# A change to a kernel

A Trainium2 kernel in raw Bass. Each change is traced through the code before it is run; then its result is given, and at the end why.

## The kernel

This version passes the check below. Parts that the changes do not touch are left out, as marked.

~~~python
from contextlib import ExitStack
import numpy as np
import concourse.bass as bass
from concourse import mybir
F32 = mybir.dt.float32
F32R = mybir.dt.float32r
BF16 = mybir.dt.bfloat16
I32 = mybir.dt.int32
U32 = mybir.dt.uint32
ALU = mybir.AluOpType
ACT = mybir.ActivationFunctionType
AX = mybir.AxisListType
MAGIC = 1.5 * 2.0**23
LN_EPS = 1e-5
XATTN_EPS = 1e-6
QUANT_FLOOR = 1e-5
PATCH_CLIP = 65536.0
def need(eng, sem, count):
    if isinstance(count, int) and count <= 0:
        return
    eng.wait_ge(sem, count)
def chain(eng, sem, count):
    done = [0]
    def link(ins, wait=need):
        done[0] += 1
        ins.then_inc(sem, 1)
        wait(eng, sem, count + done[0])
    return link
def build(nc, a, out):
    B, S, D = a["x"].shape
    J, C = a["ctx_2048"].shape[1:]
    INNER = a["L0_xattn_Wq"].shape[1]
    DH = a["L0_xattn_null_kv"].shape[1]
    H = INNER // DH
    F = a["L0_ffn_w1"].shape[0]
    E = a["L1_ffn_Wg"].shape[1]
    FF = a["L1_ffn_W1"].shape[2]
    assert S == 128 and D == 128 and C == 256 and DH == 64 and B % 4 == 0
    GB = 4
    NG = B // GB
    QH = H // 4
    JN = J + 1
    CC = C // 128
    FC = F // 128
    FFC = FF // 128
    SCALE = DH**-0.5
    CAP = B * S + 128
    TILES = 2 * B * S // 128 + E
    PADS = 2 * E
    DX = D + 1
    POWERS = 12
    CT_LAST = 4 * (NG - 2) + 3 + 8 + 1
# ... lines 53 to 57 left out
    with ctx:
        def sb(name, shape, dtype=F32):
            return ctx.enter_context(nc.sbuf_tensor(name, shape, dtype))
        def sem(name):
            return ctx.enter_context(nc.semaphore(name))
        x_res = sb("x_res", [128, B, D])
        G = sb("G", [128, 2, GB, H, JN])
# ... lines 65 to 76 left out
        before = sb("before", [128, 128], BF16)
        ones_bf = sb("ones_bf", [128, 128], BF16)
        ident = sb("ident", [128, 128])
# ... lines 80 to 108 left out
        V = sb("V", [JN, 2, H, DH + 1])
# ... lines 110 to 153 left out
        row_f = sb("row_f", [128, 2])
        row_out = sb("row_out", [128, 4, 1], U32)
        pad_row = sb("pad_row", [1, E], I32)
        tile_no = sb("tile_no", [1, TILES])
        tile_at = sb("tile_at", [1, 2, TILES], I32)
        n_rows = sb("n_rows", [1, 4, E])
        best_all = sb("best_all", [128, B, 2])
        at_all = sb("at_all", [128, B, 2])
        flat = G[:, :, :, :, :].rearrange("p a b h j -> p (a b h j)")
        taken = [0]
        def part(n):
            taken[0] += n
            assert taken[0] <= 2 * GB * H * JN
            return flat[:, taken[0] - n:taken[0]]
        wq = part(INNER)
        wk = part(CC * INNER).rearrange("p (c n) -> p c n", c=CC)
        wqT = part(INNER).rearrange("p (h d) -> p h d", d=D)
        wkT = part(CC * INNER).rearrange("p (h c) -> p h c", c=C)
        w1 = part(FC * D).rearrange("p (c d) -> p c d", c=FC)
        w2 = part(F)
        wtap = part(FC * 3 * D).rearrange("p (c t d) -> p c t d", c=FC, t=3)
        w_in = part(D)
        w2t = part(F // 2).bitcast(BF16)
        eW1 = flat[:, 0:E * FF].rearrange("p (e f) -> p e f", e=E)
        b2r = flat[:, 2 * E * FF:2 * E * FF + E * D].rearrange("p (e d) -> p e d", e=E)
        eW2 = flat[:, E * FF:2 * E * FF].rearrange("p (e c d) -> p e c d", e=E, c=FFC)
        wv = ffn[:, :, :].rearrange("p (c a) n -> p c (a n)", c=CC)
        eq = attnT[:, :, :, :].rearrange("p a c s -> p (a c s)")[:, 0:16 * J].bitcast(BF16).rearrange(
            "p (t j) -> p t j", t=32)
        at_most = ffn[0:1, :, :].rearrange("p a n -> p (a n)")[:, 0:TILES * E].rearrange("p (t e) -> p t e", e=E)
        at_most_n = ffn[0:1, :, :].rearrange("p a n -> p (a n)")[:, TILES * E:2 * TILES * E].rearrange("p (t e) -> p t e", e=E)
        tile_f = ffn[0:1, :, :].rearrange("p a n -> p (a n)")[:, 2 * TILES * E:2 * TILES * E + 6 * TILES].rearrange("p (i t) -> p i t", i=6)
        len_i = sb("len_i", [128, J], I32)
        len_f = sb("len_f", [128, J])
        len_sum = sb("len_sum", [128, J])
        len_wrap = sb("len_wrap", [128, J])
        token_no = sb("token_no", [128, 32])
        edge = sb("edge", [128, 32])
        edges = sb("edges", [B, S])
        edge_sum = sb("edge_sum", [B, S])
        zero_row = sb("zero_row", [128, 128])
        plug = sb("plug", [B, S], BF16)
        with ExitStack() as first:
            def weights(name, shape):
                return first.enter_context(nc.sbuf_tensor(name, shape, F32R))
            A_hi = weights("A_hi", [128, CC, H, D])
            A_lo = weights("A_lo", [128, CC, H, D])
            wv_hi = weights("wv_hi", [128, CC, INNER])
        eb1 = sb("eb1", [128, E, FF])
        xt = sb("xt", [128, 4, DX])
        xtT = sb("xtT", [128, 2, 128])
        hb = sb("hb", [128, 2, FF])
        hbT = sb("hbT", [128, 2, FFC, 128])
        ye = sb("ye", [128, 4, D])
        pads = sb("pads", [128, PADS, DX])
        yg = pads[:, :, :].rearrange("p t d -> p (t d)")[:, 0:4 * GB * D].rearrange("p (i b k d) -> p i b k d", i=2, b=GB, k=2)
        bank = [ctx.enter_context(nc.psum_tensor(f"bank{i}", [128, 512], F32)) for i in range(8)]
        SC, PT, AV, YH, GC, VO, T1, T2 = bank
        edge_d = nc.dram_tensor("edge_d", (B, S), F32, kind="Internal").ap()
        xe_d = nc.dram_tensor("xe_d", (E * CAP + 128 * E, DX), F32, kind="Internal").ap()
        ye_d = nc.dram_tensor("ye_d", (2 * B * S + 128 * PADS, D), F32, kind="Internal").ap()
        plug_d = nc.dram_tensor("plug_d", (B, S), BF16, kind="Internal").ap()
        ld_names = ["wq", "wk", "x0", "x1", "wv", "wout", "len", "small", "row", "edge", "plug_st", "plug", "moe"]
        ld = {n: sem(f"loaded_{n}") for n in ld_names}
        ld_rows = [sem(f"loaded_rows{i}") for i in range(2)]
        ld_patch = [sem(f"loaded_patch{i}") for i in range(2)]
        prep_pe = sem("prep_pe")
# ... lines 221 to 227 left out
        wsum_ready = sem("wsum_ready")
        wtap_ready = sem("wtap_ready")
        w2t_ready = sem("w2t_ready")
        gates_ready = sem("gates_ready")
        shift_ready = sem("shift_ready")
        main_ready = sem("main_ready")
        names = """s_done pT_done av_done oT_done G_done V_done xT_done conv_done qT_done w2_done hT_done
            T3_done L1_done T4_done gate_done dep_done cT_done y_done
            exp_ready oT_ready pT_ready G_ready xThi_ready T3_ready cThi_ready hT_ready tanh_ready qT_ready xsT_ready
            norm_ready sub_ready V_ready h1_ready h3_ready xTlo_ready cTlo_ready pick_ready conv_ready z_ready
            xq_ready x3_ready x4_ready xs_ready hp_ready dep_ready gate_taken y_taken x2_ready
            st1 st2 st3 st4 sty stc rs1 rs2 rs3 rs4 rsy rsc q_ready xb_ready cv_ready
            c_soft c_norm c_y c_st c_h2 c_conv c_gate c_pool1 c_pool2 c_pool3 c_pool4 c_pooly c_poolc
            g_exp stored c_moe moe_sum mask_ready pos_done pos_taken row_ready so_far_ready c_row
            scattered0 scattered1 n_done rows_known tiles_known padded xt_in0 xt_in1 xt_in2 xt_in3 xT_out xT_in
            h_out hb_in hbT_out hbT_in y_out ye_in ye_st0 ye_st1 ye_st2 ye_st3 pads_ready id_ready out_id got0 got1""".split()
        m = {n: sem(n) for n in names}
        raw_sem = [sem(f"raw_{n}") for n in ("y", "x", "x2", "x3", "x4", "c")]
        def valid(b, n=B):
            return not isinstance(b, int) or 0 <= b < n
        def apart(eng, sem, count):
            if isinstance(count, int) and count <= 0:
                return
            if not isinstance(count, int):
                at = counts[eng.engine]
                eng.reg_mov(at, count)
                count = at
            eng.wait_ge(main_ready, 1)
            eng.wait_ge(sem, count)
        def pad_experts(eng, experts):
            eng.wait_ge(m["rows_known"], 1)
            for e in experts:
                at = eng.value_load(pad_row[0:1, e:e + 1], min_val=0, max_val=E * CAP - 128)
                eng.dma_start(xe_d[bass.ds(at, 128), :], pads[:, e, :]).then_inc(m["padded"], 16)
        def expert(eng, i, j):
            at = tile_at[0:1, 1, i:i + 1] if isinstance(i, int) else tile_at[0:1, 1, bass.ds(i, 1)]
            e = eng.value_load(at, min_val=0, max_val=E - 1)
            eng.reg_mov(experts[eng.engine][j % 4], e)
            return e
        def expert_before(eng, j):
            return eng.snap(experts[eng.engine][(j - 2) % 4], min_val=0, max_val=E - 1)
        def G_banks(g):
            return (GC, SC, PT, AV) if isinstance(g, int) and g < 0 else (GC,)
        def upto(n, last):
            return min(n, last) if isinstance(n, int) else n
        def back(b, q, k, d):
            return b + (q - d) // 4, (q - d) % 4, (k + (q - d) // 4) % 4
        def program(eng, slot):
            def group(g):
                for j in range(16):
                    slot(g, j // 4, j % 4, 4 * g + j // 4, 16 * g + j)
            for g in (-2, -1, 0, 1):
                group(g)
            with eng.Fori(2, NG - 1) as g:
                group(g)
            for g in (NG - 1, NG):
                group(g)
# ... lines 285 to 288 left out
        SMALL = 17
        LEN_LOADS = 4
        NULL_LOADS = 4
        @block.sync
        def _(sp):
# ... lines 294 to 304 left out
            for dst, src in (
                (tap_gain[:, :, :], a["L0_ffn_conv_w"].rearrange("(c p) o t -> p c (o t)", p=128)),
                (gates[:, 0:2], a["g_xattn"].partition_broadcast(128)),
                (gates[:, 2:4], a["g_ffn"].partition_broadcast(128)),
                (w_in, a["L1_xattn_W_in"]),
                (g_res[:, :], a["L1_xattn_g_res"].rearrange("(p o) -> p o", o=1)),
                (ln_gain[:, :], a["L0_xattn_ln_scale"].partition_broadcast(128)),
                (ln_shift[:, :], a["L0_xattn_ln_bias"].partition_broadcast(128)),
                (w_gate[:, :], a["L1_ffn_Wg"]),
                (conv_b[:, :], a["L0_ffn_conv_b"].partition_broadcast(128)),
                (b_in[:, :], a["L1_xattn_b_in"].partition_broadcast(J)),
                (g_init[:, :], a["L1_xattn_g_init"][0:D].partition_broadcast(J)),
            ):
                sp.dma_start(dst, src).then_inc(ld["small"], 16)
# ... lines 319 to 329 left out
            sp.dma_start(plug_d, plug[:, :]).then_inc(ld["plug_st"], 16)
            sp.wait_ge(ld["plug_st"], 16)
            sp.dma_start(plug_rows[:, :, :], plug_d.partition_broadcast(J)).then_inc(ld["plug"], 16)
            def slot(g, k, q, b, s):
                if q == 0:
                    if not isinstance(b, int) or 0 <= b + 9 < CT_LAST:
                        need(sp, m["cT_done"], b + 8)
                        sp.dma_start(rows[:, (k + 1) % 2, :], a["ctx_2048"][(b + 9) % B]).then_inc(ld_rows[(k + 1) % 2], 16)
                    if valid(b - 1):
                        need(sp, m["hp_ready"], b - 2)
                        sp.dma_start(patch[:, (k + 1) % 2, :], a["ctx_2048"][b - 1]).then_inc(ld_patch[(k + 1) % 2], 16)
            program(sp, slot)
            for i in range(2):
                sp.wait_ge(ld_rows[i], 16 * ((CT_LAST + 2 - i) // 2))
            sp.wait_ge(m["s_done"], 4 * B)
            sp.dma_start(eW1, a["L1_ffn_W1"].rearrange("e p f -> p e f")).then_inc(ld["moe"], 16)
            sp.dma_start(eW2, a["L1_ffn_W2"].rearrange("e (c p) d -> p e c d", p=128)).then_inc(ld["moe"], 16)
            sp.dma_start(b2r, a["L1_ffn_b2"].partition_broadcast(128)).then_inc(ld["moe"], 16)
            sp.wait_ge(m["G_done"], 16 * NG)
            sp.dma_start(eb1[:, :, :], a["L1_ffn_b1"].partition_broadcast(128)).then_inc(ld["moe"], 16)
            sp.wait_ge(m["pads_ready"], 2)
            sp.dma_start(xe_d[E * CAP:E * CAP + 128 * E, :].rearrange("(t p) d -> p t d", p=128), pads[:, E:PADS, :])\
                .then_inc(m["padded"], 16)
            pad_experts(sp, range(0, E // 2))
            for i in range(2):
                sp.wait_ge(m[f"scattered{i}"], 16 * B)
            sp.wait_ge(m["tiles_known"], 1)
            sp.wait_ge(m["padded"], 16 * (E + 1))
            def load_tile(u, j):
                at = sp.value_load(tile_at[0:1, 0, bass.ds(4 * u + j, 1)], min_val=0, max_val=E * CAP + 128 * (E - 1))
                sp.dma_start(xt[:, j, :], xe_d[bass.ds(at, 128), :]).then_inc(m[f"xt_in{j}"], 16)
            for j in range(4):
                load_tile(0, j)
            with sp.Fori(1, TILES // 4) as u:
                for j in range(4):
                    sp.wait_ge(m["xT_out"], 4 * u - 3 + j)
                    sp.wait_ge(m["out_id"], 4 * u - 3 + j)
                    load_tile(u, j)
            out_v = out.rearrange("(t b) s d -> t s b d", b=GB)
            with sp.Fori(0, NG) as t:
                sp.wait_ge(m["moe_sum"], 2 * GB * (t + 1))
                sp.dma_start(out_v[t], x_res[:, bass.ds(GB * t, GB), :]).then_inc(m["stored"], 16)
            sp.wait_ge(m["stored"], 16 * NG)
        @block.gpsimd
        def _(pool):
            pool.memset(nullk[:, :], 0.0).then_inc(prep_pool, 1)
            pool.memset(V[:, :, :, :], 1.0).then_inc(prep_pool, 1)
            pool.memset(ident[:, :], 0.0).then_inc(prep_pool, 1)
            pool.memset(ones[:, :], 1.0).then_inc(prep_pool, 1)
            pool.memset(half[:, :], -0.5).then_inc(prep_pool, 1)
# ... lines 380 to 384 left out
            step = chain(pool, prep_pool, 9)
            step(pool.affine_select(out=ident[:, :], in_=ident[:, :], compare_op=ALU.not_equal, fill=1.0, base=0,
                                    pattern=[[-1, 128]], channel_multiplier=1))
            for i in range(4):
# ... lines 389 to 410 left out
            def rstd(b, var, root, ready, sem_c, src, eps, stat):
                apart(pool, stat, b + 1)
                step = chain(pool, sem_c, b)
                step(pool.tensor_scalar(var[:, :], src, eps, None, ALU.add))
                pool.tensor_tensor(root[:, :], var[:, :], half[0:root.shape[0], :], ALU.pow).then_inc(ready, 1)
            def slot(g, k, q, b, s):
                if isinstance(b, int) and b == B + 1 and q == 0:
                    pool.wait_ge(m["V_done"], 4 * B)
                    pool.wait_ge(m["G_done"], 16 * NG)
                    pool.memset(pads[:, :, :], 0.0).then_inc(m["pads_ready"], 1)
                    pool.wait_ge(m["pads_ready"], 1)
                    pool.iota(pads[:, :, D], pattern=[[128, PADS]], base=2 * B * S, channel_multiplier=1,
                              allow_small_or_imprecise_dtypes=True).then_inc(m["pads_ready"], 1)
                if q == 0:
                    if valid(b - 2):
# ... lines 426 to 474 left out
            def put(u, j):
                i = 4 * u + j
                apart(pool, m["ye_in"], i + 1)
                apart(pool, m["out_id"], i + 1)
                pool.indirect_dma_start(ye_d, bass.IndirectOffsetOnAxis(ap=row_out[:, j, :], axis=0), ye[:, j, :], None)\
                    .then_inc(m[f"ye_st{j}"], 16)
            for j in range(4):
                put(0, j)
# ... lines 483 to 485 left out
            for j in range(4):
                pool.wait_ge(m[f"ye_st{j}"], 16 * (TILES // 4))
        JOBS = 21
        A_JOBS = range(6, 14)
        TAP_JOBS = range(17, 20)
        def a_job(n):
            r = (n - 6) % 4
            return (n - 6) // 4, 8 * (r // 2) + r % 2
        def low_parts(n):
            return sum(j in A_JOBS or j in TAP_JOBS for j in range(n))
        @block.tensor
        def _(pe):
# ... lines 498 to 547 left out
            def split3(o, w_hi, w_lo, x_hi, x_lo, first, last):
                pe.matmul(o, w_lo, x_hi, start=first, stop=False)
                pe.matmul(o, w_hi, x_lo, start=False, stop=False)
                return pe.matmul(o, w_hi, x_hi, start=False, stop=last)
            def slot(g, k, q, b, s):
                if q == 3 and valid(b - 4):
# ... lines 554 to 556 left out
                    pe.matmul(AV[:, 264:264 + E], before[:, :], mask[:, :], start=True, stop=False)
                    pe.matmul(AV[:, 264:264 + E], ones_bf[:, :], so_far[:, :], start=False, stop=True).then_inc(m["pos_done"], 1)
                if valid(s - 2, 4 * B):
                    t = s - 2
# ... lines 561 to 572 left out
                if valid(b):
# ... lines 574 to 576 left out
                    pe.matmul(SC[:, 0:QH * JN], hT[:, k % 2, :],
                              G[:, g % 2, k, QH * q:QH * q + QH, :].rearrange("p h j -> p (h j)"),
                              start=True, stop=True).then_inc(m["s_done"], 1)
                if valid(b + 1):
                    need(pe, m["cv_ready"], 2 * (b + 2))
# ... lines 582 to 588 left out
                if q == 1 and valid(b - 4):
                    need(pe, m["xs_ready"], b - 3)
                    need(pe, m["x4_ready"], b - 3)
                    pe.transpose(T2[:, 0:S], xs[:, k % 2, 0, 0:D], ident[:, :]).then_inc(m["T4_done"], 1)
                if q == 1 and valid(b - 3):
                    need(pe, m["qT_ready"], b - 2)
# ... lines 595 to 597 left out
                if q == 2 and valid(b - 2):
                    need(pe, m["xq_ready"], b - 1)
                    need(pe, m["x3_ready"], b - 2)
                    pe.transpose(T1[:, 0:S], xq[:, :], ident[:, :]).then_inc(m["xT_done"], 1)
                if q == 3:
                    if valid(b - 3):
# ... lines 604 to 606 left out
                        pe.matmul(T2[:, 0:D], h3T[:, :], w_inT[:, :], start=True, stop=False)
                        pe.matmul(T2[:, 0:D], pick[:, :], dep[:, :], start=False, stop=True).then_inc(m["L1_done"], 1)
                    if valid(b - 2):
                        need(pe, m["hp_ready"], b - 1)
                        need(pe, m["conv_ready"], b - 1)
                        pe.matmul(T1[0:J, 0:D], scanT[:, :], hp[:, :], start=True, stop=True).then_inc(m["dep_done"], 1)
                if valid(s - 1, 4 * B):
                    t = s - 1
# ... lines 615 to 620 left out
                if valid(g + 1, NG):
# ... lines 622 to 627 left out
                    for c in range(CC):
                        mm = split3(to[:, 0:GB * J], A_hi[:, c, h, :], A_lo[:, c, h, :],
                                    ctxT_hi[:, (g + 1) % 2, c, :], ctxT_lo[:, (g + 1) % 2, c, :], c == 0, c == CC - 1)
                    mm.then_inc(m["G_done"], 1)
                if q == 0 and valid(b - 3):
                    need(pe, m["q_ready"], b - 2)
# ... lines 634 to 637 left out
                if q == 1:
                    if valid(b - 4):
                        need(pe, m["xsT_ready"], b - 3)
                        pe.matmul(T2[:, 0:E], xsT[:, :], w_gate[:, :], start=True, stop=True).then_inc(m["gate_done"], 1)
                    if not isinstance(b, int) or 0 <= b + 8 < CT_LAST:
                        need(pe, ld_rows[k % 2], 16 * (2 * g + (k + 8) // 2 + 1))
# ... lines 644 to 650 left out
                if q == 2:
                    if valid(b + 1):
# ... lines 653 to 655 left out
                        need(pe, m["y_taken"], b - 1)
                        pe.transpose(YH[:, 0:S], h1[:, :], ident[:, :]).then_inc(m["hT_done"], 1)
                    if valid(b - 2):
                        need(pe, m["xThi_ready"], b - 1)
# ... lines 660 to 664 left out
                    if valid(b - 3):
                        need(pe, m["h3_ready"], b - 2)
                        need(pe, m["gate_taken"], b - 3)
                        pe.transpose(T2[:, 0:S], h3[:, :], ident[:, :]).then_inc(m["T3_done"], 1)
                if q == 3 and valid(b - 1):
                    need(pe, m["oT_ready"], 4 * b)
# ... lines 671 to 674 left out
                                       start=(i == 0), stop=(i == INNER // 128 - 1))
                    mm.then_inc(m["y_done"], 1)
                if valid(s - 3, 4 * B):
                    t = s - 3
                    bt, qt, kt = back(b, q, k, 3)
                    need(pe, m["norm_ready"], t + 1)
                    need(pe, m["oT_ready"], t)
                    need(pe, m["V_ready"], upto(s + 5, 4 * B))
                    for i in range(2):
                        mm = pe.transpose(VO[:, 256 + 128 * i:384 + 128 * i], attn[:, qt % 2, 128 * i:128 * i + 128], ident[:, :])
                    mm.then_inc(m["oT_done"], 1)
            program(pe, slot)
            pe.wait_ge(m["so_far_ready"], B)
            pe.wait_ge(m["pos_taken"], B)
            pe.matmul(AV[:, 264:264 + E], ones_bf[:, :], so_far[:, :], start=True, stop=True).then_inc(m["n_done"], 1)
            pe.wait_ge(ld["moe"], 64)
            pe.wait_ge(m["tiles_known"], 1)
            def transpose_rows(i, j):
                pe.wait_ge(m[f"xt_in{j % 4}"], 4 * (i - j % 4) + 16)
                need(pe, m["xT_in"], i - 1)
                pe.transpose(bank[j % 2][:, 0:128], xt[:, j % 4, 0:D], ident[:, :]).then_inc(m["xT_out"], 1)
            def tile(i, j, n=TILES):
                if valid(i, n):
                    e = expert(pe, i, j)
                    pe.wait_ge(m["xT_in"], i + 1)
                    need(pe, m["hb_in"], i - 1)
                    pe.matmul(bank[2 + j % 2][:, :], xtT[:, j % 2, :], eW1[:, e, :], start=True, stop=True)\
                        .then_inc(m["h_out"], 1)
                if valid(i + 1, n):
                    transpose_rows(i + 1, j + 1)
                if valid(i - 2, n):
                    w = eW2[:, expert_before(pe, j), :, :]
                    pe.wait_ge(m["hbT_in"], i - 1)
                    need(pe, m["ye_in"], i - 3)
                    for c in range(FFC):
                        mm = pe.matmul(bank[6 + j % 2][:, 0:D], hbT[:, j % 2, c, :], w[:, c, :], start=(c == 0), stop=(c == FFC - 1))
                    mm.then_inc(m["y_out"], 1)
                if valid(i - 1, n):
                    pe.wait_ge(m["hb_in"], i)
                    need(pe, m["hbT_in"], i - 2)
                    for c in range(FFC):
                        mm = pe.transpose(bank[4 + (j + 1) % 2][:, 128 * c:128 * c + 128], hb[:, (j + 1) % 2, 128 * c:128 * c + 128], ident[:, :])
                    mm.then_inc(m["hbT_out"], 1)
            transpose_rows(0, 0)
            for j in range(4):
                tile(j, j)
            with pe.Fori(1, TILES // 4 - 1) as u:
                for j in range(4):
                    tile(4 * u + j, j)
            for j in range(6):
                tile(TILES - 4 + j, j)
        @block.scalar
        def _(act):
            for i in range(LEN_LOADS):
                act.dma_start(len_i[B * i:B * i + B, :], a["mask_BxS2_if0"]).then_inc(ld["len"], 16)
            act.dma_start(w1, a["L0_ffn_w1"].rearrange("(c p) d -> p c d", p=128)).then_inc(ld["small"], 16)
            act.dma_start(w2, a["L0_ffn_w2"]).then_inc(ld["small"], 16)
            for n in range(JOBS):
                b8 = bank[n % 8]
                act.wait_ge(prep_pe, n + 1)
                if n < 2:
                    ins = act.activation(wqT[:, 4 * n:4 * n + 4, :].rearrange("p h d -> p (h d)"), b8[:, :], ACT.Copy, scale=SCALE)
                elif n < 6:
                    ins = act.activation(wkT[:, 2 * (n - 2):2 * (n - 2) + 2, :].rearrange("p h c -> p (h c)"), b8[:, :], ACT.Copy)
                elif n < 14:
                    c, h0 = a_job(n)
                    ins = act.activation(A_hi[:, c, h0:h0 + 7:2, :], b8[:, :].rearrange("p (h d) -> p h d", h=4), ACT.Copy)
                elif n == 14:
                    ins = act.activation(gnull[:, :], b8[:, 0:H], ACT.Copy)
                elif n == 15:
                    ins = act.activation(wmean[:, :], b8[:, 0:2], ACT.Copy, scale=1.0 / (F * D))
                elif n == 16:
                    ins = act.activation(w_inT[:, :], b8[:, 0:128], ACT.Copy, scale=g_res[:, :])
                elif n < 20:
                    ins = act.activation(tap_hi[:, n - 17, :], b8[:, :], ACT.Copy)
                else:
                    ins = act.activation(w2q[:, :, :].rearrange("p c d -> p (c d)"), b8[:, 0:256].bitcast(BF16), ACT.Copy)
                ins.then_inc(prep_act, 1)
                if n == 13:
                    act.wait_ge(ld["wv"], 16)
# ... lines 755 to 758 left out
            def slot(g, k, q, b, s):
# ... lines 760 to 791 left out
                if valid(s - 1, 4 * B):
# ... lines 793 to 796 left out
                    act.activation(probsT[:, qt % 2, :, :].rearrange("p h s -> p (h s)"), PT[0:JN, :], ACT.Copy)\
                        .then_inc(m["pT_ready"], 1)
                if valid(g + 1, NG):
                    h = 4 * k + q
                    n = 16 * (g + 1) + h
                    need(act, m["G_done"], n + 1)
                    need(act, m["s_done"], 16 * g)
                    act.activation(G[:, (g + 1) % 2, :, h, 0:J], G_banks(g)[h % len(G_banks(g))][:, 0:GB * J].rearrange("p (b j) -> p b j", b=GB), ACT.Copy)\
                        .then_inc(m["G_ready"], 1)
                if q == 0 and valid(b - 3):
                    need(act, m["qT_done"], b - 2)
                    need(act, m["w2_done"], b - 3)
                    act.activation(q3T[:, :, :].rearrange("p c s -> p (c s)"), T1[:, 0:256].bitcast(BF16), ACT.Copy)\
                        .then_inc(m["qT_ready"], 1)
                if q == 1 and (not isinstance(b, int) or 0 <= b + 8 < CT_LAST):
                    need(act, m["cT_done"], b + 9)
                    need(act, m["G_done"], 16 * (g + 1))
                    need(act, m["cv_ready"], upto(2 * (b + 1), 2 * B))
                    act.activation(ctxT_hi[:, g % 2, :, k * J:k * J + J], YH[:, 0:CC * J].rearrange("p (c j) -> p c j", c=CC), ACT.Copy)\
# ... lines 816 to 820 left out
                        act.activation(hT[:, (k + 1) % 2, :], YH[:, 0:S], ACT.Copy).then_inc(m["hT_ready"], 1)
                    if valid(b - 3):
                        need(act, m["T3_done"], b - 2)
                        need(act, m["L1_done"], b - 3)
                        act.activation(h3T[:, :], T2[:, 0:S], ACT.Copy).then_inc(m["T3_ready"], 1)
            program(act, slot)
            act.wait_ge(m["c_moe"], 1)
            act.activation(gp[:, 1, :], gp[:, 0, :], ACT.Exp).then_inc(m["g_exp"], 1)
            act.wait_ge(m["pads_ready"], 2)
            pad_experts(act, range(E // 2, E))
            def tile(i, j, n=TILES):
                if valid(i, n):
                    act.wait_ge(m["xT_out"], i + 1)
                    need(act, m["h_out"], i - 1)
                    act.activation(xtT[:, j % 2, :], bank[j % 2][:, 0:128], ACT.Copy).then_inc(m["xT_in"], 1)
                if valid(i - 2, n):
                    act.wait_ge(m["hbT_out"], i - 1)
                    need(act, m["y_out"], i - 3)
                    act.activation(hbT[:, j % 2, :, :].rearrange("p c t -> p (c t)"), bank[4 + j % 2][:, :], ACT.Relu)\
                        .then_inc(m["hbT_in"], 1)
            for j in range(4):
                tile(j, j)
            with act.Fori(1, TILES // 4) as u:
                for j in range(4):
                    tile(4 * u + j, j)
            for j in range(2):
                tile(TILES + j, j)
            for j in range(4):
                act.wait_ge(m[f"ye_st{j}"], 16 * (TILES // 4))
            y_v = ye_d[0:2 * B * S, :].rearrange("(t b p k) d -> t p b k d", b=GB, p=S, k=2)
            for i in range(2):
                act.dma_start(yg[:, i, :, :, :], y_v[i]).then_inc(m[f"got{i}"], 16)
            with act.Fori(1, NG // 2) as u:
                for i in range(2):
                    act.wait_ge(m["moe_sum"], 2 * GB * (2 * u + i - 1))
                    act.dma_start(yg[:, i, :, :, :], y_v[2 * u + i]).then_inc(m[f"got{i}"], 16)
        @block.vector
        def _(dve):
            step = chain(dve, prep_chain, 0)
            dve.wait_ge(ld["len"], 16 * LEN_LOADS)
            dve.wait_ge(prep_pool, 16)
            step(dve.tensor_scalar(len_f[:, :], len_i[:, :], PATCH_CLIP, -PATCH_CLIP, ALU.min, ALU.max))
# ... lines 863 to 869 left out
            dve.wait_ge(ld["small"], 16 * SMALL)
            dve.tensor_reduce(wsum[:, 0:1], w1, AX.XY, ALU.add, apply_absolute_value=True).then_inc(wsum_ready, 1)
            dve.tensor_reduce(wsum[:, 1:2], w2, AX.X, ALU.add, apply_absolute_value=True).then_inc(wsum_ready, 1)
            for n in A_JOBS:
                c, h0 = a_job(n)
                dve.wait_ge(prep_act, n + 1)
                dve.tensor_tensor(A_lo[:, c, h0:h0 + 7:2, :], bank[n % 8][:, :].rearrange("p (h d) -> p h d", h=4),
                                  A_hi[:, c, h0:h0 + 7:2, :].bitcast(F32), ALU.subtract).then_inc(prep_dve, 1)
            dve.wait_ge(ld["row"], 16)
# ... lines 879 to 903 left out
            for i in range(2):
                ins = dve.tensor_copy(G[:, i, :, :, J], gnull[:, :].unsqueeze(1).broadcast_to([128, GB, H]))
            ins.then_inc(main_ready, 1)
            dve.wait_ge(ld["x0"], 16)
            dve.wait_ge(ld["x1"], 16)
            dve.wait_ge(ld["plug"], 16)
            dve.wait_ge(prep_pool, 17)
            def stats(b, src, raw, ready, written=None):
                if written:
                    apart(dve, written, b + 1)
                dve.bn_stats(raw[:, :], src).then_inc(ready, 1)
            def moments(b, raw, mv, ready, done):
                apart(dve, ready, b + 1)
                dve.bn_aggr(mv[:, :], raw[:, :]).then_inc(done, 1)
            def norm_by(dst, src, mv, root):
                return dve.tensor_scalar(dst, src, mv[:, 0:1], root[:, 0:1], ALU.subtract, ALU.mult)
            def slot(g, k, q, b, s):
# ... lines 921 to 948 left out
                if q == 0:
# ... lines 950 to 969 left out
                    if valid(b - 4):
                        dve.tensor_copy(xs[:, k % 2, :, D], result_row[:, b - 4, :]).then_inc(m["id_ready"], 1)
                    if valid(b - 2):
                        stats(b - 2, x_res[:, b - 2, :], raw2, raw_sem[2], m["x2_ready"])
# ... lines 974 to 1086 left out
            n = [0]
            def row(ins):
                n[0] += 1
                ins.then_inc(m["c_moe"], 1)
                dve.wait_ge(m["c_moe"], n[0])
            row(dve.tensor_tensor(gp[:, 0, :], best_all[:, :, 1], best_all[:, :, 0], ALU.subtract))
# ... lines 1093 to 1100 left out
            dve.wait_ge(m["q_ready"], B)
            dve.wait_ge(m["G_done"], 16 * NG)
            dve.wait_ge(m["V_done"], 4 * B)
            no_of = tile_no[:, :].unsqueeze(2).broadcast_to([1, TILES, E])
            row(dve.tensor_tensor(at_most, n_rows[0:1, 3, :].unsqueeze(1).broadcast_to([1, TILES, E]), no_of, ALU.is_le))
            row(dve.tensor_reduce(tile_f[:, 0, :], at_most, AX.X, ALU.add))
            row(dve.tensor_tensor(at_most_n, at_most, n_rows[0:1, 2, :].unsqueeze(1).broadcast_to([1, TILES, E]), ALU.mult))
            row(dve.tensor_reduce(tile_f[:, 1, :], at_most_n, AX.X, ALU.add))
            row(dve.tensor_tensor(tile_f[:, 2, :], tile_no[:, :], tile_f[:, 1, :], ALU.subtract))
            row(dve.tensor_scalar(tile_f[:, 3, :], tile_f[:, 0, :], float(CAP), None, ALU.mult))
            row(dve.scalar_tensor_tensor(tile_f[:, 4, :], tile_f[:, 2, :], 128.0, tile_f[:, 3, :], ALU.mult, ALU.add))
            row(dve.tensor_copy(tile_at[:, 0, :], tile_f[:, 4, :]))
            dve.tensor_scalar(tile_at[:, 1, :], tile_f[:, 0, :], float(E - 1), None, ALU.min).then_inc(m["tiles_known"], 1)
            dve.wait_ge(m["tiles_known"], 1)
            dve.wait_ge(m["g_exp"], 1)
            row(dve.tensor_scalar(gp[:, 2, :], gp[:, 1, :], 1.0, None, ALU.add))
            row(dve.reciprocal(gp[:, 3, :], gp[:, 2, :]))
            row(dve.tensor_scalar(gp[:, 3, :], gp[:, 3, :], gates[:, 3:4], None, ALU.mult))
            row(dve.tensor_tensor(gp[:, 4, :], gp[:, 1, :], gp[:, 3, :], ALU.mult))
            dve.wait_ge(ld["moe"], 64)
            def tile(i, j, n=TILES):
                if valid(i, n):
                    e = expert(dve, i, j)
                    dve.wait_ge(m["h_out"], i + 1)
                    need(dve, m["hbT_out"], i - 1)
                    dve.tensor_tensor(hb[:, j % 2, :], bank[2 + j % 2][:, :], eb1[:, e, :], ALU.add).then_inc(m["hb_in"], 1)
                    need(dve, m[f"ye_st{j % 4}"], 4 * (i - j % 4))
                    dve.tensor_copy(row_out[:, j % 4, :], xt[:, j % 4, D:DX]).then_inc(m["out_id"], 1)
                if valid(i - 2, n):
                    e = expert_before(dve, j)
                    dve.wait_ge(m["y_out"], i - 1)
                    if not isinstance(i, int) or i >= 6:
                        dve.wait_ge(m[f"ye_st{(j + 2) % 4}"], 4 * (i - 2 - (j + 2) % 4) if isinstance(i, int) else 4 * (i - j) + (-16 + 16 * (j // 2)))
                    dve.tensor_tensor(ye[:, (j + 2) % 4, :], bank[6 + j % 2][:, 0:D], b2r[:, e, :], ALU.add).then_inc(m["ye_in"], 1)
            for j in range(8):
                tile(j, j)
            with dve.Fori(2, TILES // 4) as u:
                for j in range(4):
                    tile(4 * u + j, j)
            for j in range(2):
                tile(TILES + j, j)
            def add(u, i):
                t = 2 * u + i
                dve.wait_ge(m[f"got{i}"], 16 * (u + 1))
                for kk in range(2):
                    for jb in range(GB):
                        x_at = x_res[:, GB * t + jb, :]
                        dve.scalar_tensor_tensor(x_at, yg[:, i, jb, kk, :], gp[:, 3 + kk, bass.ds(GB * t + jb, 1)],
                                                 x_at, ALU.mult, ALU.add).then_inc(m["moe_sum"], 1)
                    dve.wait_ge(m["moe_sum"], 2 * GB * t + GB * (kk + 1))
            with dve.Fori(0, NG // 2) as u:
                for i in range(2):
                    add(u, i)
_INS = ["x", "ctx_2048", "mask_BxS2_if0", "g_xattn", "g_ffn", "L0_xattn_Wq", "L0_xattn_Wkv", "L0_xattn_null_kv",
        "L0_xattn_Wout", "L0_xattn_ln_scale", "L0_xattn_ln_bias", "L0_ffn_w1", "L0_ffn_conv_w", "L0_ffn_conv_b",
        "L0_ffn_w2", "L1_xattn_W_in", "L1_xattn_b_in", "L1_xattn_g_res", "L1_xattn_g_init", "L1_ffn_Wg", "L1_ffn_W1",
        "L1_ffn_b1", "L1_ffn_W2", "L1_ffn_b2"]
def kernel(**inputs):
    import concourse.bacc as bacc
    from concourse.bass_utils import run_bass_kernel_spmd
    nc = bacc.Bacc("TRN2", target_bir_lowering=False, num_devices=1)
    arrays, handles = {}, {}
    for name in _INS:
        arr = np.ascontiguousarray(inputs[name])
        arrays[name] = arr
        handles[name] = nc.dram_tensor(name, arr.shape, mybir.dt.from_np(arr.dtype), kind="ExternalInput").ap()
    out = nc.dram_tensor("out", arrays["x"].shape, F32, kind="ExternalOutput").ap()
# ... lines 1168 to 1171 left out
~~~

## The check

Each version is built for the chip and then run in the instruction-level simulator with its race detector on. The run must end, and the outputs must be finite and agree with the reference within bounds. A version can fail by a data race, a semaphore race, a deadlock, NaN or inf, wrong values, a read of memory that it has not written, or a refusal by the build. The simulator fills memory that was never written with NaN and refuses most reads of bytes that still belong to an earlier tile. The race detector takes semaphore waits and drains, with what follows from them, as order. Queue order serves between TensorE's matmuls and transposes, except in the row-tile case below; on another engine it does not order a compute instruction's write after an earlier compute instruction's read, whatever the distance. It also counts as data races, when nothing orders them, two engines on one PSUM bank and 32-partition quadrant, reads included; two matmuls from different row tiles of one tiling mode into one bank and quadrant; and two Pool instructions in which different Q7 cores both read or both write the same 16 partitions, the cores being counted from each operand's start partition. A wait on an engine's compute instruction covers its earlier compute instructions. Most reads of SBUF or PSUM bytes last written under another tensor's name are refused, padding included.

## Change 1, to the kernel above

~~~diff
--- before.py
+++ after.py
@@ -174,9 +174,9 @@
         wtap = part(FC * 3 * D).rearrange("p (c t d) -> p c t d", c=FC, t=3)
         w_in = part(D)
         w2t = part(F // 2).bitcast(BF16)
-        eW1 = flat[:, 0:E * FF].rearrange("p (e f) -> p e f", e=E)
-        b2r = flat[:, 2 * E * FF:2 * E * FF + E * D].rearrange("p (e d) -> p e d", e=E)
-        eW2 = flat[:, E * FF:2 * E * FF].rearrange("p (e c d) -> p e c d", e=E, c=FFC)
+        eW1 = flat[:, 0:E * (FF + FFC)].rearrange("p (e f) -> p e f", e=E)
+        b2r = flat[:, E * (2 * FF + FFC):E * (2 * FF + FFC + D)].rearrange("p (e d) -> p e d", e=E)
+        eW2 = flat[:, E * (FF + FFC):E * (2 * FF + FFC)].rearrange("p (e c d) -> p e c d", e=E, c=FFC)
         wv = ffn[:, :, :].rearrange("p (c a) n -> p c (a n)", c=CC)
         eq = attnT[:, :, :, :].rearrange("p a c s -> p (a c s)")[:, 0:16 * J].bitcast(BF16).rearrange(
             "p (t j) -> p t j", t=32)
@@ -199,10 +199,9 @@
             A_hi = weights("A_hi", [128, CC, H, D])
             A_lo = weights("A_lo", [128, CC, H, D])
             wv_hi = weights("wv_hi", [128, CC, INNER])
-        eb1 = sb("eb1", [128, E, FF])
+        w1_now = sb("w1_now", [128, 2, FF + FFC])
         xt = sb("xt", [128, 4, DX])
         xtT = sb("xtT", [128, 2, 128])
-        hb = sb("hb", [128, 2, FF])
         hbT = sb("hbT", [128, 2, FFC, 128])
         ye = sb("ye", [128, 4, D])
         pads = sb("pads", [128, PADS, DX])
@@ -240,7 +239,7 @@
             c_soft c_norm c_y c_st c_h2 c_conv c_gate c_pool1 c_pool2 c_pool3 c_pool4 c_pooly c_poolc
             g_exp stored c_moe moe_sum mask_ready pos_done pos_taken row_ready so_far_ready c_row
             scattered0 scattered1 n_done rows_known tiles_known padded xt_in0 xt_in1 xt_in2 xt_in3 xT_out xT_in
-            h_out hb_in hbT_out hbT_in y_out ye_in ye_st0 ye_st1 ye_st2 ye_st3 pads_ready id_ready out_id got0 got1""".split()
+            h_out w1_in hbT_in y_out ye_in ye_st0 ye_st1 ye_st2 ye_st3 pads_ready id_ready out_id got0 got1""".split()
         m = {n: sem(n) for n in names}
         raw_sem = [sem(f"raw_{n}") for n in ("y", "x", "x2", "x3", "x4", "c")]
         def valid(b, n=B):
@@ -342,11 +341,12 @@
             for i in range(2):
                 sp.wait_ge(ld_rows[i], 16 * ((CT_LAST + 2 - i) // 2))
             sp.wait_ge(m["s_done"], 4 * B)
-            sp.dma_start(eW1, a["L1_ffn_W1"].rearrange("e p f -> p e f")).then_inc(ld["moe"], 16)
+            sp.dma_start(eW1[:, :, 0:FF], a["L1_ffn_W1"].rearrange("e p f -> p e f")).then_inc(ld["moe"], 16)
             sp.dma_start(eW2, a["L1_ffn_W2"].rearrange("e (c p) d -> p e c d", p=128)).then_inc(ld["moe"], 16)
             sp.dma_start(b2r, a["L1_ffn_b2"].partition_broadcast(128)).then_inc(ld["moe"], 16)
-            sp.wait_ge(m["G_done"], 16 * NG)
-            sp.dma_start(eb1[:, :, :], a["L1_ffn_b1"].partition_broadcast(128)).then_inc(ld["moe"], 16)
+            for e in range(E):
+                sp.dma_start(eW1[:, e, FF:FF + FFC], a["L1_ffn_b1"][e].rearrange("(c p) -> p c", p=128),
+                             allow_slow_non_contiguous=True).then_inc(ld["moe"], 16)
             sp.wait_ge(m["pads_ready"], 2)
             sp.dma_start(xe_d[E * CAP:E * CAP + 128 * E, :].rearrange("(t p) d -> p t d", p=128), pads[:, E:PADS, :])\
                 .then_inc(m["padded"], 16)
@@ -687,7 +687,7 @@
             pe.wait_ge(m["so_far_ready"], B)
             pe.wait_ge(m["pos_taken"], B)
             pe.matmul(AV[:, 264:264 + E], ones_bf[:, :], so_far[:, :], start=True, stop=True).then_inc(m["n_done"], 1)
-            pe.wait_ge(ld["moe"], 64)
+            pe.wait_ge(ld["moe"], 16 * (3 + E))
             pe.wait_ge(m["tiles_known"], 1)
             def transpose_rows(i, j):
                 pe.wait_ge(m[f"xt_in{j % 4}"], 4 * (i - j % 4) + 16)
@@ -695,11 +695,13 @@
                 pe.transpose(bank[j % 2][:, 0:128], xt[:, j % 4, 0:D], ident[:, :]).then_inc(m["xT_out"], 1)
             def tile(i, j, n=TILES):
                 if valid(i, n):
-                    e = expert(pe, i, j)
                     pe.wait_ge(m["xT_in"], i + 1)
-                    need(pe, m["hb_in"], i - 1)
-                    pe.matmul(bank[2 + j % 2][:, :], xtT[:, j % 2, :], eW1[:, e, :], start=True, stop=True)\
-                        .then_inc(m["h_out"], 1)
+                    pe.wait_ge(m["w1_in"], i + 1)
+                    need(pe, m["hbT_in"], i - 1)
+                    for c in range(FFC):
+                        mm = pe.matmul(bank[2 + j % 2][:, 128 * c:128 * c + 128], w1_now[:, j % 2, 128 * c:128 * c + 128],
+                                       xtT[:, j % 2, :], start=True, stop=True)
+                    mm.then_inc(m["h_out"], 1)
                 if valid(i + 1, n):
                     transpose_rows(i + 1, j + 1)
                 if valid(i - 2, n):
@@ -709,12 +711,8 @@
                     for c in range(FFC):
                         mm = pe.matmul(bank[6 + j % 2][:, 0:D], hbT[:, j % 2, c, :], w[:, c, :], start=(c == 0), stop=(c == FFC - 1))
                     mm.then_inc(m["y_out"], 1)
-                if valid(i - 1, n):
-                    pe.wait_ge(m["hb_in"], i)
-                    need(pe, m["hbT_in"], i - 2)
-                    for c in range(FFC):
-                        mm = pe.transpose(bank[4 + (j + 1) % 2][:, 128 * c:128 * c + 128], hb[:, (j + 1) % 2, 128 * c:128 * c + 128], ident[:, :])
-                    mm.then_inc(m["hbT_out"], 1)
+                if valid(i, n):
+                    expert(pe, i, j)
             transpose_rows(0, 0)
             for j in range(4):
                 tile(j, j)
@@ -833,18 +831,20 @@
                     act.wait_ge(m["xT_out"], i + 1)
                     need(act, m["h_out"], i - 1)
                     act.activation(xtT[:, j % 2, :], bank[j % 2][:, 0:128], ACT.Copy).then_inc(m["xT_in"], 1)
-                if valid(i - 2, n):
-                    act.wait_ge(m["hbT_out"], i - 1)
+                if valid(i - 1, n):
+                    act.wait_ge(m["h_out"], i)
+                    act.wait_ge(m["w1_in"], i)
                     need(act, m["y_out"], i - 3)
-                    act.activation(hbT[:, j % 2, :, :].rearrange("p c t -> p (c t)"), bank[4 + j % 2][:, :], ACT.Relu)\
-                        .then_inc(m["hbT_in"], 1)
+                    for c in range(FFC):
+                        ins = act.activation(hbT[:, (j + 1) % 2, c, :], bank[2 + (j + 1) % 2][:, 128 * c:128 * c + 128], ACT.Relu,
+                                             bias=w1_now[:, (j + 1) % 2, FF + c:FF + c + 1])
+                    ins.then_inc(m["hbT_in"], 1)
             for j in range(4):
                 tile(j, j)
             with act.Fori(1, TILES // 4) as u:
                 for j in range(4):
                     tile(4 * u + j, j)
-            for j in range(2):
-                tile(TILES + j, j)
+            tile(TILES, 0)
             for j in range(4):
                 act.wait_ge(m[f"ye_st{j}"], 16 * (TILES // 4))
             y_v = ye_d[0:2 * B * S, :].rearrange("(t b p k) d -> t p b k d", b=GB, p=S, k=2)
@@ -1117,28 +1117,33 @@
             row(dve.reciprocal(gp[:, 3, :], gp[:, 2, :]))
             row(dve.tensor_scalar(gp[:, 3, :], gp[:, 3, :], gates[:, 3:4], None, ALU.mult))
             row(dve.tensor_tensor(gp[:, 4, :], gp[:, 1, :], gp[:, 3, :], ALU.mult))
-            dve.wait_ge(ld["moe"], 64)
+            dve.wait_ge(ld["moe"], 16 * (3 + E))
+            def take_weight(i, j):
+                e = expert(dve, i, j)
+                need(dve, m["h_out"], i - 1)
+                need(dve, m["hbT_in"], i - 1)
+                dve.tensor_copy(w1_now[:, j % 2, :], eW1[:, e, :]).then_inc(m["w1_in"], 1)
             def tile(i, j, n=TILES):
                 if valid(i, n):
-                    e = expert(dve, i, j)
-                    dve.wait_ge(m["h_out"], i + 1)
-                    need(dve, m["hbT_out"], i - 1)
-                    dve.tensor_tensor(hb[:, j % 2, :], bank[2 + j % 2][:, :], eb1[:, e, :], ALU.add).then_inc(m["hb_in"], 1)
+                    dve.wait_ge(m["xT_out"], i + 1)
                     need(dve, m[f"ye_st{j % 4}"], 4 * (i - j % 4))
                     dve.tensor_copy(row_out[:, j % 4, :], xt[:, j % 4, D:DX]).then_inc(m["out_id"], 1)
+                if valid(i + 1, n):
+                    take_weight(i + 1, j + 1)
                 if valid(i - 2, n):
                     e = expert_before(dve, j)
                     dve.wait_ge(m["y_out"], i - 1)
                     if not isinstance(i, int) or i >= 6:
                         dve.wait_ge(m[f"ye_st{(j + 2) % 4}"], 4 * (i - 2 - (j + 2) % 4) if isinstance(i, int) else 4 * (i - j) + (-16 + 16 * (j // 2)))
                     dve.tensor_tensor(ye[:, (j + 2) % 4, :], bank[6 + j % 2][:, 0:D], b2r[:, e, :], ALU.add).then_inc(m["ye_in"], 1)
+            take_weight(0, 0)
             for j in range(8):
                 tile(j, j)
-            with dve.Fori(2, TILES // 4) as u:
+            with dve.Fori(2, TILES // 4 - 1) as u:
                 for j in range(4):
                     tile(4 * u + j, j)
-            for j in range(2):
-                tile(TILES + j, j)
+            for j in range(6):
+                tile(TILES - 4 + j, j)
             def add(u, i):
                 t = 2 * u + i
                 dve.wait_ge(m[f"got{i}"], 16 * (u + 1))
~~~

### Trace

1. The hunks in order.
 - Views in `G`: `eW1` rows widen to FF+FFC; `eW2` and `b2r` shift up.
 - SBUF: `eb1` and `hb` go; `w1_now` [128, 2, FF+FFC] comes.
 - Semaphores: `hb_in` and `hbT_out` go; `w1_in` comes.
 - SP: E small bias loads replace the `eb1` load and its `G_done` wait.
 - PE: `moe` count becomes 16*(3+E); FFC matmuls give the transposed hidden tile in banks 2/3; the transposes into banks 4/5 go; `expert` moves to the end of the tile.
 - ACT: Relu with bias from banks 2/3, now for tile i-1; one tail trip.
 - DVE: `take_weight` fills `w1_now`; the bank read goes; the loop is split differently.

2. Sizes. Bank-wide outputs give FF=512 and FFC=4. Each `w1_now` row is 516 floats, so the buffer is 4128 bytes per partition, replacing 4096 for `hb` and all of `eb1`. SBUF use does not grow. The `G` views need E*1156 floats instead of E*1152. J and E are not printed, so that total cannot be formed; growth is 4 floats per expert.

3. Does the early bias load touch bytes still in use? Its target is now `eW1[:, e, FF:FF+FFC]` inside `G`, behind `sp.wait_ge(m["s_done"], 4 * B)`, which covers the last score matmuls reading `G`. The removed `G_done` wait guarded `eb1` over the old `A_hi` bytes. `w1_now` now lies there, and DVE passes `dve.wait_ge(m["G_done"], 16 * NG)` before its first copy. `xt` is loaded after `pads_ready`, whose Pool producer waits for `G_done` and `V_done`. `xtT`, `hbT` and `ye` are written later still. Ordered.

4. Are the operands right? The bias source "(c p) -> p c" puts b1[e, 128c+p] at partition p, column FF+c. The matmul has stationary `w1_now[:, j % 2, 128c:...]` (d by f) and moving `xtT` (d by token), so chunk c yields f=128c+p on partition p. The [128,1] bias fits that partition, and Relu(h+b) lands in `hbT` as f by token, the layout that the second matmul takes as stationary. Four `start=True` matmuls in one bank clear bits but not data (the Trainium skill, PSUM page), and none accumulates. The math holds. DMA count: 3+E loads of 16 each, matching both waits.

5. Registers. PE tile i reads slot (j-2)%4, set at the end of tile i-2. DVE sets slot (j+1)%4 for tile i+1 while slot (j+2)%4 holds tile i-2; these differ. In the DVE loop the last u is TILES/4-2, whose last prefetch is tile TILES-4. The tail's j=3 has i+1=TILES and skips it. Every expert is loaded once.

6. `w1_now` reuse. `take_weight(2)` waits for h_out>=1 and hbT_in>=1, so both the PE and the ACT readers of tile 0 are finished. In general i-1 counts tiles 0..i-2, exactly the previous owner of slot i%2. First reads wait for w1_in>=i+1 on PE and >=i on ACT. Closed for the first, middle and last trips.

7. Banks 2/3. PE for tile i waits for hbT_in>=i-1, so ACT has read tile i-2 from the same bank. ACT reads tile i-1 after h_out>=i, while PE may write only the other bank. DVE reads only banks 6/7 in this phase. No bank overlap.

8. `xt` and `row_out`. DVE waits for xT_out>=i+1, and PE had waited for `xt_in` before that transpose, so the row numbers are present. SP reloads slot j after both xT_out and out_id. `row_out` reuse keeps its `ye_st` wait. `xtT` for tile i is overwritten after h_out>=i-1, covering its reader, tile i-2.

9. `hbT` reuse: does the shifted ACT stage still wait for the right reader? The old ACT stage handled tile i-2, whose slot was previously tile i-4's; y_out>=i-3 covered tiles 0..i-4, exactly right. The new stage handles tile i-1, written to `hbT[:, (j + 1) % 2, ...]`. The previous owner is tile i-3, whose read needs y_out>=i-2. The printed line is still `need(act, m["y_out"], i - 3)`, one short.

10. First trips by hand. ACT at i=3 writes tile 2 to hbT slot 0; `need` with count 0 emits nothing. Its other waits are xT_out>=4, h_out>=1, h_out>=3 and w1_in>=3. PE tile(2) issues h(2), giving h_out=3; then the transpose of tile 3, giving xT_out=4; and only then the y matmuls of tile 0, which read `hbT[:, 0, c, :]`. Both PE counts are reached before that read. A wait on them covers earlier PE instructions, not this later one.

11. Could `w1_in` order it indirectly? w1_in>=3 is tile 2's copy, made in DVE tile(1) before any y_out wait: the y part needs i-2>=0. Its own waits are h_out>=1 and hbT_in>=1. Nothing behind it includes y_out>=1. A middle trip is the same: ACT at i=21 writes tile 20 to slot 0 after y_out>=18, covering tiles 0..17, while y(18) reads slot 0 and sits behind h(20) and transpose(21) on PE. DVE's take_weight(20), in its tile 19, follows y_out>=17 only. At the last trip, i=TILES, tile TILES-1 is written after y_out>=TILES-3, one short of reader TILES-3. The read and the overwrite are unordered in every trip.

12. Progress. PE h(i) needs w1_in>=i+1 from DVE tile(i-1), which needs hbT_in>=i-1 from ACT tile(i-1); its y_out>=i-4 precedes h(i) on PE. No cycle appears, so the run reaches the conflict.

13. Weighing. Layout, registers, banks and `w1_now` hold. The fault is the stale y_out count for the two-slot `hbT`: an ACT write and PE reads of the same SBUF bytes with no ordering path, first at tile 2 against tile 0. Wrong values are possible from the same overlap, but the race detector should report the missing order on any schedule. The forecast is a data race.

Verdict before the run: it fails with a data race (chance of passing: 4 in 100).

### Result

The version failed with a data race.

~~~text
RaceCondition: Single-core race (core 0)
WRITE(hbT) without proper synchronization with prior op READ(hbT) which is PE instruction #4236, but this WRITE is only synchronized with PE instructions through #4235.
Prior Instruction I-5946 :  PE Matmult out=[dt.float32@bank6_set:[[512, 128], [1, 128]]] in=[dt.float32@G_set:R[PE_tmp_5944][[9984, 128], [1, 128]], dt.float32@hbT_set:[[1024, 128], [1, 128]]] start_tensor_calc=True stop_tensor_calc=False tile_size=(128, 128) tile_position=(0, 0) 
Current Instruction I-8289 : ACT Activation wait:S[w1_in]>=3 out=[dt.float32@hbT_set:[[1024, 128], [1, 128]]] in=[dt.float32@bank2_set:[[512, 128], [1, 128]], dt.float32@w1_now_set+512:[[1032, 128], [1, 1]], 1, 0] func=ActivationFunctionType.Relu 
~~~

## Trying a fix

Steps 9 and 10 found it: I-8289, waiting on w1_in>=3, is ACT's Relu writing tile 2 into hbT; I-5946, PE #4236 into bank6, is tile 0's first y matmul, beyond the synchronized #4235. The y_out count must become i - 2.

~~~diff
--- before.py
+++ after.py
@@ -835,5 +835,5 @@
                     act.wait_ge(m["h_out"], i)
                     act.wait_ge(m["w1_in"], i)
-                    need(act, m["y_out"], i - 3)
+                    need(act, m["y_out"], i - 2)
                     for c in range(FFC):
                         ins = act.activation(hbT[:, (j + 1) % 2, c, :], bank[2 + (j + 1) % 2][:, 128 * c:128 * c + 128], ACT.Relu,
~~~

With y_out>=i-2, ACT writes tile i-1 only after PE finished reading tile i-3, through i=TILES. The new risk is a cycle, but y(i-3) sits in PE tile i-1 and needs hbT_in>=i-2 and ye_in>=i-4, both from earlier trips. The other two-slot counts recount correctly. A hidden fault in left-out lines or the moved buffers remains possible, though no printed order suggests one, so a pass is likely. Chance of passing: 90 in 100.

The patched version passed the check.

The pass confirms the one-count mend within the simulator; the patched version was not run on a chip. It cures the fault and adds no surplus order, since the count is exactly that of the slot's previous owner. It gives up the overlap of the Relu for tile i-1 with the y matmuls of tile i-3. Four `hbT` slots, indexed alike in ACT and PE, would be another place to mend.

## Why change 1 failed

The deciding rule is the check's: a read and a later write of the same bytes on two engines must be ordered by semaphore waits or drains, or by what follows from them. Before the change the stage handled tile i-2, so the same `y_out` line counted its slot's last reader. The Trainium skill's overview says unsynchronized access by parallel engines is a real hazard: a chip could overwrite hidden values while PE still reads them; wrong output is possible, not run.

The trace in hindsight. The forecast of a data race was right. Step 9 decided it by recounting the slot's previous owner, and step 10 showed by the order of PE's instructions that the waits on `xT_out` and `h_out` give no path, and step 11 showed the same for `w1_in`. Two statements are false. Step 10 lists `h_out>=1` among ACT's waits at i=3, but `need(act, m["h_out"], i - 1)` gives 2 there; the later wait for 3 covers it, so the conclusion stands. Step 11 says "The read and the overwrite are unordered in every trip"; at i=1 and i=2 the slots hold no earlier tile, so the conflict starts at i=3. Its last trip does hold: at i=TILES the wait is TILES-3, while the reader, tile TILES-3, raises `y_out` to TILES-2. The patched version's pass supports the steps on `w1_now`, the operand layout, the registers and the bias loads as far as the simulator sees.

To carry over. When a software-pipeline stage is moved to another tile, recompute each reuse wait: the tile now written minus the number of slots is the slot's previous owner, and this wait or another must order the write after that owner's last read.
